# A change to a kernel

A Trainium2 kernel in raw Bass. Each change is traced through the code before it is run; then its result is given, and at the end why.

## The inputs

From the reference program:

~~~python
kernel_name = 'mk_gnn_resnorm_d1_gnn_r32_e8a216'
_drawn_inputs = setup_inputs
def setup_inputs(seed: int=0):
    np.random.seed(seed)
    _w = jnp.asarray
    def _rec_inputs():
        import jax
        import jax.numpy as jnp
        _gk = jax.random.key(seed)
        x = -0.0005121 + 1.001 * jax.random.normal(jax.random.fold_in(_gk, 1), (3125, 64), jnp.float32)
        _s = jax.random.randint(jax.random.fold_in(_gk, 2), (25000,), 0, 3125, jnp.int32)
        _d = jax.random.randint(jax.random.fold_in(_gk, 3), (25000,), 0, 3125, jnp.int32)
        _loop = jnp.arange(3125, dtype=jnp.int32)
        src = jnp.concatenate([_s, _d, _loop])
        dst = jnp.concatenate([_d, _s, _loop])
        _o = jnp.argsort(dst, stable=True)
        src = src[_o]
        dst = dst[_o]
        edge_weight1 = jax.random.uniform(jax.random.fold_in(_gk, 12), (53125, 1), jnp.float32, 0.0, 0.999999)
        return (x, src, dst, edge_weight1)
    x, src, dst, edge_weight1 = _rec_inputs()
    def _L0_gnn_setup():
        import jax, jax.numpy as jnp
        import numpy as np
        N_NODES = 50000
        N_EDGES = 25000
        NODE_NF = 64
        HIDDEN_NF = 128
        def _linear_params(key, fan_in, fan_out):
            kw, kb = jax.random.split(key)
            bound = 1.0 / np.sqrt(fan_in)
            W = jax.random.uniform(kw, (fan_in, fan_out), minval=-bound, maxval=bound, dtype=jnp.float32)
            b = jax.random.uniform(kb, (fan_out,), minval=-bound, maxval=bound, dtype=jnp.float32)
            return (W, b)
        key = jax.random.key(seed)
        ks = jax.random.split(key, 8)
        h = jax.random.normal(ks[0], (N_NODES, NODE_NF), dtype=jnp.float32)
        row = jax.random.randint(ks[1], (N_EDGES,), 0, N_NODES)
        col = jax.random.randint(ks[2], (N_EDGES,), 0, N_NODES)
        dist = jax.random.uniform(ks[3], (N_EDGES, 1), dtype=jnp.float32)
        eW1, eb1 = _linear_params(ks[4], 2 * NODE_NF + 1, HIDDEN_NF)
        eW2, eb2 = _linear_params(ks[5], HIDDEN_NF, HIDDEN_NF)
        nW1, nb1 = _linear_params(ks[6], HIDDEN_NF + NODE_NF, HIDDEN_NF)
        nW2, nb2 = _linear_params(ks[7], HIDDEN_NF, NODE_NF)
        return {'h': h, 'row': row, 'col': col, 'dist': dist, 'eW1': eW1, 'eb1': eb1, 'eW2': eW2, 'eb2': eb2, 'nW1': nW1, 'nb1': nb1, 'nW2': nW2, 'nb2': nb2}
    _L0_gnn_all = _L0_gnn_setup()
    _L0_gnn_in = {k: v for k, v in _L0_gnn_all.items() if k in ('eW1', 'eb1', 'eW2', 'eb2', 'nW1', 'nb1', 'nW2', 'nb2')}
    del _L0_gnn_all
    return {'x': x, 'src': src, 'dst': dst, 'edge_weight1': edge_weight1, 'L0_gnn_eW1': _L0_gnn_in['eW1'], 'L0_gnn_eb1': _L0_gnn_in['eb1'], 'L0_gnn_eW2': _L0_gnn_in['eW2'], 'L0_gnn_eb2': _L0_gnn_in['eb2'], 'L0_gnn_nW1': _L0_gnn_in['nW1'], 'L0_gnn_nb1': _L0_gnn_in['nb1'], 'L0_gnn_nW2': _L0_gnn_in['nW2'], 'L0_gnn_nb2': _L0_gnn_in['nb2']}
def setup_inputs(seed=0):
    import zlib
    import numpy as np
    out = dict(_drawn_inputs(seed))
    spreads = {}
    factors = {'edge_weight1': 39.441, 'L0_gnn_nb1': 4.257}
    for name, (base, spread) in spreads.items():
        noise = np.random.default_rng([zlib.crc32(name.encode()), seed]).standard_normal(out[name].shape)
        drawn = base * np.exp(spread * noise) if base else spread * noise
        out[name] = jnp.asarray(drawn.astype(out[name].dtype))
    for name, factor in factors.items():
        out[name] = (out[name] * factor).astype(out[name].dtype)
    return out
~~~

## The kernel

This version passes the check below. Parts that the changes do not touch are left out, as marked.

~~~python
from contextlib import ExitStack
import concourse.bass as bass
from concourse import mybir
F32 = mybir.dt.float32
BF16 = mybir.dt.bfloat16
I32 = mybir.dt.int32
ALU = mybir.AluOpType
ACT = mybir.ActivationFunctionType
AX = mybir.AxisListType
ENG = mybir.EngineType
NODES, NF, HID = 3125, 64, 128
EDGES = 53125
LO = 125
WIN = NODES // LO
EP = 125
ECOL = EDGES // EP
SLOT = 128
GT = 4
SPLITS = 3
EPS = 1e-5
ROUND = 1.5 * 2.0 ** 23
LOAD = [50, 30, 40, 46, 52, 52, 52, 52, 51]
CHUNKS = len(LOAD)
COL0 = [sum(LOAD[:k]) for k in range(CHUNKS)]
EVEN = [n + n % 2 for n in LOAD]
LEFT = WIN * (SLOT - 1)
def full_tiles(k):
    n = (EP * LOAD[k] + (LEFT if k else 0)) // SLOT
    return n + 1 - n % 2
FULL = [full_tiles(k) for k in range(CHUNKS)]
COLS = [n + WIN for n in FULL]
SURE = [-(-(EP * sum(LOAD[:k + 1]) - LEFT) // SLOT) for k in range(CHUNKS)]
FLUSH = EDGES // SLOT
TILES = FLUSH + WIN
GROUPS = TILES // GT
TABLE = 512
CMAX, NMAX, BATCH = max(COLS), max(EVEN), 6
V = 4
HALF = WIN // 2 + 1
WSPLIT = [(0, HALF), (HALF, WIN)]
RING = 6
ENC = 8192
TAG = 1 << 29
assert sum(LOAD) == ECOL and TILES % GT == 0 and all(n % 2 == 0 for n in LOAD[:-1]) and V * CMAX <= 512
assert all(EP * COL0[k] // SLOT + FULL[k] <= TABLE for k in range(CHUNKS)) and EP * max(LOAD) + SLOT <= 8000
def chunk_of(g):
    for k in range(CHUNKS):
        if GT * (g + 1) <= SURE[k]:
            return k
    return CHUNKS - 1
def batches(k):
    return [(a, min(BATCH, LOAD[k] - a)) for a in range(0, LOAD[k], BATCH)]
MATCH, SCAN, TOTAL, OFFSET, SUM, SLOTS, DEST, WINDOW, SORT, READ, CARRY, CLOSE, ENCODE, NODE_X, RESIDUAL = (
    "match", "scan", "total", "offset", "sum", "slots", "dest", "window", "sort", "read", "carry", "close", "encode",
    "node_x", "residual")
VECTOR, TENSOR = {}, {}
def at(table, step, *parts):
    table.setdefault(step, []).extend(parts)
def sorts(k, *steps):
    for i, s in enumerate(steps):
        at(VECTOR, s, (SORT, k, i))
        at(TENSOR, s, (SORT, k, i))
    assert len(steps) == len(batches(k))
def plan():
    at(TENSOR, 0, (CARRY, 1, 0))
    sorts(1, 1, 1, 1, 2, 2)
    at(TENSOR, 2, (CLOSE, 1, 0))
    at(VECTOR, 3, (READ, 1, 0), (ENCODE, 2, 0), (MATCH, 2, 0), (SCAN, 2, 0), (SCAN, 2, 1), (TOTAL, 2, 0))
    at(TENSOR, 6, (CARRY, 2, 0))
    at(TENSOR, 5, (OFFSET, 2, 0))
    at(VECTOR, 5, (OFFSET, 2, 0), (SUM, 2, 0))
    at(TENSOR, 6, (DEST, 2, 0))
    at(VECTOR, 6, (SUM, 2, 1), (SLOTS, 2, 0))
    at(VECTOR, 7, (DEST, 2, 0))
    at(TENSOR, 7, (WINDOW, 2, 0))
    at(VECTOR, 8, (WINDOW, 2, 0))
    sorts(2, 8, 8, 8, 9, 9, 10, 10)
    at(TENSOR, 10, (CLOSE, 2, 0))
    at(VECTOR, 10, (ENCODE, 3, 0), (MATCH, 3, 0))
    at(VECTOR, 11, (READ, 2, 0), (SCAN, 3, 0), (SCAN, 3, 1), (TOTAL, 3, 0))
    at(TENSOR, 12, (OFFSET, 3, 0))
    at(VECTOR, 12, (ENCODE, 4, 0))
    at(VECTOR, 13, (OFFSET, 3, 0), (SUM, 3, 0))
    at(TENSOR, 13, (CARRY, 3, 0))
    at(TENSOR, 14, (DEST, 3, 0))
    at(VECTOR, 14, (SUM, 3, 1), (SLOTS, 3, 0), (DEST, 3, 0))
    at(TENSOR, 14, (WINDOW, 3, 0))
    at(VECTOR, 15, (WINDOW, 3, 0))
    sorts(3, 15, 15, 16, 16, 17, 17, 18, 18)
    at(TENSOR, 18, (CLOSE, 3, 0))
    at(VECTOR, 19, (READ, 3, 0))
    for k in range(4, CHUNKS):
        a = 17 + 12 * (k - 4)
        at(VECTOR, a - 2, (MATCH, k, 0))
        at(VECTOR, a - 1, (SCAN, k, 0))
        at(VECTOR, a, (SCAN, k, 1), (TOTAL, k, 0))
        at(TENSOR, a, (OFFSET, k, 0))
        at(VECTOR, a + 2, (OFFSET, k, 0))
        at(TENSOR, a + 2, (DEST, k, 0))
        at(VECTOR, a + 3, (SUM, k, 0))
        at(VECTOR, a + 4, (DEST, k, 0))
        at(TENSOR, a + 4, (WINDOW, k, 0))
        at(VECTOR, a + 5, (SUM, k, 1))
        at(TENSOR, a + 6, (CARRY, k, 0))
        at(VECTOR, a + 6, (WINDOW, k, 0), (SLOTS, k, 0))
        steps = [23, 23, 24, 25, 25, 26, 27, 27, 28] if k == 4 else list(range(a + 6, a + 6 + len(batches(k))))
        sorts(k, *steps)
        last = steps[-1]
        at(TENSOR, last, (CLOSE, k, 0))
        at(VECTOR, last + 2, (READ, k, 0))
    for n in range(6):
        at(TENSOR, 84 + 2 * n, (NODE_X, n, 0))
    for i in range(4):
        at(VECTOR, 85 + 2 * i, (RESIDUAL, 0, i))
plan()
assert all((READ, k, 0) in sum((VECTOR.get(s, []) for s in range(SURE[k - 1] // GT - 1)), []) for k in range(1, CHUNKS))
CODED = {0: (0, COL0[1]), 1: (COL0[1], COL0[2]), 2: (COL0[2], COL0[3]), 3: (COL0[3], COL0[4]), 4: (COL0[4], ECOL)}
CODED_STEP = {4: 2, 12: 3, 14: 4}
CARRY_AT = {s: k for s, parts in TENSOR.items() for name, k, i in parts if name == CARRY}
BAT0 = [sum(len(batches(j)) for j in range(k)) for k in range(CHUNKS)]
FLUSH_GROUP = FLUSH // GT
SPANS = [(max(0, GT * n - FLUSH % GT), GT * n + GT - FLUSH % GT) for n in range(TILES // GT - FLUSH_GROUP)]
assert SPANS[-1][1] == WIN
PAIRS = [(b, min(b + 2, WIN)) for b in range(0, WIN, 2)]
PAIR_SPANS = [(a, min(a + 4, len(PAIRS))) for a in range(0, len(PAIRS), 4)]
PARTS = [(s, b, min(b + 4, WIN)) for s in range(1, SPLITS) for b in range(0, WIN, 4)]
USE_PQ = len(PAIR_SPANS)
USE_PARTS = USE_PQ + len(PAIRS)
USES = USE_PARTS + len(PARTS)
def part_use(s, b1):
    if s == 0:
        return USE_PQ + (b1 + 1) // 2 - 1
    return USE_PARTS + PARTS.index((s, (b1 - 1) // 4 * 4, b1))
OUT_SPANS = [(0, SPANS[1][1])] + SPANS[2:]
OUTS = len(OUT_SPANS)
LAST_SPLIT = [(0, 13), (13, 21), (21, WIN)]
ACT_SQUARES = (0, 1, 3)
ROWS = [(0, 112), (112, LO)]
def build(nc, x, src, dst, edge_weight, eW1, eb1, eW2, eb2, nW1, nb1, nW2, nb2, out):
    with ExitStack() as ctx:
        def sb(name, shape, dt=F32):
            return ctx.enter_context(nc.sbuf_tensor(name, shape, dt))
        def ps(name, shape, dt=F32):
            return ctx.enter_context(nc.psum_tensor(name, shape, dt))
        def sem(name):
            return ctx.enter_context(nc.semaphore(name))
        q_table = nc.dram_tensor("q_table", [NODES, HID], F32).ap()
# ... lines 148 to 161 left out
        before = sb("before", [128, 128])
# ... lines 163 to 168 left out
        bw_part = sb("bw_part", [SPLITS, 2, SPLITS, HID], BF16)
# ... lines 170 to 180 left out
        p_table = sb("p_table", [128, WIN, SPLITS, HID], BF16)
        agg = [sb(f"agg{i}", [HID, NODES]) for i in range(2)]
        src_i = sb("src_i", [EP, ECOL], I32)
# ... lines 184 to 243 left out
        dest_ps = [t[0:V * WIN, 64:65] for t in flat_ps]
        upto_ps = [t[0:WIN, 66:67] for t in flat_ps]
        window_ps = [t[0:1, 128:256] for t in flat_ps]
        pre_ps = [ps(f"pre_ps{i}", [128, 512]) for i in range(2)]
        e_ps = [ps(f"e_ps{i}", [128, 512]) for i in range(2)]
        seg_ps = ps("seg_ps", [128, 512])
        y_banks = [e_ps[1], turn_ps, pre_ps[0], e_ps[0], turn_ps, pre_ps[0]]
        hid_banks = [flat_ps[0], flat_ps[1]] * 3 + [pre_ps[1]]
        work_ps = [pre_ps[0], pre_ps[1], e_ps[0], e_ps[1]]
        names = ("src_in dst_in w_landed x_in w1_in b2_in_sem w2_in nodes_in iotas_ready fills_ready zeros_ready "
                 "v_done ident_ready consts_ready agg_clear work_ready work_read wc_in "
                 "b2_ps_ready b2_copied q_stored enc_ready load_ready "
                 "totals_ready offsets_ready dest_ready dests_ready upto_ready window_ready window_read rest_ready restT_ready "
                 "to_ready hots_ready sort_mm sorted_ready index_ready sort_read w_split w_full w_parted "
                 "hot_ready w_placed hotT_ps_ready hotT_ready hot32_ready pre_ready h1_ready e_ready e2_ready seg_ready "
                 "agg_added agg_whole hx_ps_ready hx_ready x_centred hid_ps_ready hid_summed hid_ready y_ready y_read ln_var ln_squares ln_sd ln_done out_stored").split()
        (src_in, dst_in, w_landed, x_in, w1_in, b2_in_sem, w2_in, nodes_in, iotas_ready, fills_ready, zeros_ready,
         v_done, ident_ready, consts_ready, agg_clear, work_ready, work_read, wc_in,
         b2_ps_ready, b2_copied, q_stored, enc_ready, load_ready,
         totals_ready, offsets_ready, dest_ready, dests_ready, upto_ready, window_ready, window_read, rest_ready, restT_ready,
         to_ready, hots_ready, sort_mm, sorted_ready, index_ready, sort_read, w_split, w_full, w_parted,
         hot_ready, w_placed, hotT_ps_ready, hotT_ready, hot32_ready, pre_ready, h1_ready, e_ready, e2_ready, seg_ready,
         agg_added, agg_whole, hx_ps_ready, hx_ready, x_centred, hid_ps_ready, hid_summed, hid_ready, y_ready, y_read, ln_var, ln_squares, ln_sd, ln_done, out_stored) = (
            sem(n) for n in names)
        rows_in = [sem(f"rows_in{i}") for i in range(RING)]
        HOTS = 1 + V
        FILLS = 7
        def table(t, t0, n, width):
            flat = t[:].rearrange("p t e -> p (t e)")
            at = slice(t0 * width, (t0 + n) * width) if isinstance(t0, int) else bass.ds(t0 * width, n * width)
            return flat[:, at].rearrange("p (t e) -> p t e", e=width)
        def windows_of(t, n):
            b0, b1 = SPANS[n]
            return t[:, 0:(b1 - b0) * LO].rearrange("p (b l) -> p b l", b=b1 - b0)
        block = ctx.enter_context(nc.Block())
        @block.sync
        def _(sp):
            for a, b in ROWS:
                sp.dma_start(src_i[a:b, :], src.rearrange("(p t) -> p t", p=EP)[a:b, :]).then_inc(src_in, 16)
            for a, b in ROWS:
                sp.dma_start(w_in[a:b, :], edge_weight.rearrange("(p t) o -> p (t o)", p=EP)[a:b, :]).then_inc(w_landed, 16)
            for a, b in ROWS:
                sp.dma_start(dst_i[a:b, :], dst.rearrange("(p t) -> p t", p=EP)[a:b, :]).then_inc(dst_in, 16)
            sp.dma_start(eb1_sb[:], eb1.rearrange("(f a) -> f a", a=1)).then_inc(w2_in, 16)
            sp.dma_start(bw_in[:, 0, :], eb2.rearrange("(a f) -> a f", a=1)).then_inc(b2_in_sem, 16)
            sp.dma_start(bw_in[:, 1, :], eW1[2 * NF:2 * NF + 1, :]).then_inc(b2_in_sem, 16)
            sp.dma_start(w2_sb[:], eW2).then_inc(w2_in, 16)
            for e in range(2):
                sp.dma_start(n1x_sb[NF * e:NF * e + NF, e, :], nW1[0:NF, :]).then_inc(nodes_in, 16)
            sp.dma_start(n1a_sb[:], nW1[NF:NF + HID, :]).then_inc(nodes_in, 16)
            sp.dma_start(nb1_sb[:], nb1.rearrange("(f a) -> f a", a=1)).then_inc(nodes_in, 16)
            sp.dma_start(n2_sb[:], nW2).then_inc(nodes_in, 16)
            sp.dma_start(nb2_sb[:], nb2.rearrange("(a f) -> a f", a=1).to_broadcast([LO, NF])).then_inc(nodes_in, 16)
            q_rows_out = q_table.rearrange("(p b) f -> p b f", b=WIN)
            for n0, n1 in ((0, 7), (7, len(PAIRS))):
                sp.wait_ge(work_read, USE_PQ + n1)
                b0, b1 = PAIRS[n0][0], PAIRS[n1 - 1][1]
                for a, b in ROWS:
                    sp.dma_start(q_rows_out[a:b, b0:b1, :], q_sb[a:b, b0:b1, :]).then_inc(q_stored, 16)
            sp.wait_ge(b2_copied, SPLITS)
            sp.dma_start(p_table[LO:128].rearrange("p b s f -> p b (s f)"),
                         bw_part[:, 1].rearrange("p s f -> p (s f)").unsqueeze(1).to_broadcast([SPLITS, WIN, SPLITS * HID])) \
                .then_inc(wc_in, 16)
            for i, (b0, b1) in enumerate(LAST_SPLIT):
                sp.wait_ge(ln_done, i + 1)
                for a, b in ROWS:
                    sp.dma_start(out.rearrange("(p b) f -> p b f", b=WIN)[a:b, b0:b1, :],
                                 yc[a:b, b0:b1, :]).then_inc(out_stored, 16)
            sp.wait_ge(out_stored, 32 * len(LAST_SPLIT))
        @block.scalar
        def _(act):
            A = nc.scalar
            for a, b in ROWS:
                act.dma_start(x_sb[a:b, :], x.rearrange("(p b) f -> p (b f)", b=WIN)[a:b, :]).then_inc(x_in, 16)
            for e in range(2):
                act.dma_start(w1_sb[NF * e:NF * e + NF, :, e, :],
                              eW1[0:2 * NF, :].rearrange("(q p) f -> p q f", q=2)).then_inc(w1_in, 16)
            def clear(t):
                A.activation(t[:], ones[:, 0:1].to_broadcast([HID, NODES]), ACT.Copy, scale=0.0).then_inc(agg_clear, 1)
            act.wait_ge(fills_ready, 1)
            clear(agg[0])
            def twice(values):
                return values.unsqueeze(2).to_broadcast([EP, values.shape[1], 2])
            def high(t, a, b):
                return t[:, a:b].bitcast(BF16).rearrange("p (c e) -> p c e", e=2)[:, :, 1]
            def load_twice(v, a, b):
                t = w_in if v == 0 else enc_i[:, v - 1, :]
                A.activation(load[:, a:b, v, :], twice(high(t, a, b)), ACT.Copy).then_inc(load_ready, 1)
            def load_coded(k):
                act.wait_ge(enc_ready, k + 1)
                for v in range(1, V):
                    load_twice(v, *CODED[k])
            def split_weights(k):
                n, c = FULL[k], COLS[k]
                bank = sort_ps[k % 2]
                act.wait_ge(sort_read, k + 1)
                where = [(starts(k) if k else 0, n, slice(0, n))]
                if k == CHUNKS - 1:
                    where.append((FLUSH, WIN, slice(n, c)))
                parts = [bank[:, 0, :], w_rest[:, 1, :], w_rest[:, 2, :]]
                for s in range(SPLITS):
                    if s == 1:
                        act.wait_ge(w_split, k + 1)
                    for t0, size, cols in where:
                        if cols.start:
                            last.then_inc(w_full, 1)
                            act.wait_ge(w_full, s + 1)
                        last = A.activation(table(w_parts, t0, size, SPLITS)[:, :, s], parts[s][:, cols], ACT.Copy)
                    if s == 0 and k < CHUNKS - 1:
                        A.activation(rest[:], bank[:, :, n:n + WIN], ACT.Copy).then_inc(rest_ready, 1)
                last.then_inc(w_parted, 1)
            def starts(k):
                return nc.values_load_multi_w_load_instructions(
                    queue_i[0:1, k:k + 1], engines=(ENG.Activation,), min_val=0, max_val=EP * COL0[k] // SLOT,
                    skip_runtime_bounds_check_because="no more full tiles than edges / 128")[1][0]
            for n, (q0, q1) in enumerate(PAIR_SPANS):
                act.wait_ge(work_ready, n + 1)
                r = 2 * NF if 2 * q1 <= WIN else NF
                A.activation(xT[0:r, q0:q1, :],
                             work_ps[n % 4][0:r, 0:(q1 - q0) * LO].rearrange("p (b l) -> p b l", b=q1 - q0),
                             ACT.Copy).then_inc(work_read, 1)
            for q, (b0, b1) in enumerate(PAIRS):
                n = b1 - b0
                act.wait_ge(work_ready, USE_PQ + q + 1)
                both = work_ps[(USE_PQ + q) % 4][0:LO, 0:2 * n * HID].rearrange("p (q b f) -> p q b f", q=2, b=n)
                A.activation(p_table[0:LO, b0:b1, 0, :], both[:, 0], ACT.Copy)
                A.activation(q_sb[:, b0:b1, :], both[:, 1], ACT.Copy).then_inc(work_read, 1)
                if q == 2:
                    act.wait_ge(w_landed, 32)
                    load_twice(0, 0, ECOL)
                if q == 6:
                    load_coded(0)
            for s in range(SPLITS):
                act.wait_ge(b2_ps_ready, s + 1)
                A.activation(bw_part[:, :, s, :], seg_ps[0:SPLITS, 0:2 * HID].rearrange("p (a f) -> p a f", a=2), ACT.Copy).then_inc(b2_copied, 1)
            act.wait_ge(b2_ps_ready, SPLITS + 1)
            A.activation(b2_rows[:], seg_ps[0:SPLITS, 2 * HID:3 * HID].unsqueeze(1).to_broadcast([SPLITS, GT, HID]),
                         ACT.Copy).then_inc(b2_copied, 1)
            clear(agg[1])
            for i, (s, b0, b1) in enumerate(PARTS):
                act.wait_ge(work_ready, USE_PARTS + i + 1)
                A.activation(p_table[0:LO, b0:b1, s, :],
                             work_ps[(USE_PARTS + i) % 4][0:LO, 0:(b1 - b0) * HID].rearrange("p (b f) -> p b f", b=b1 - b0),
                             ACT.Copy).then_inc(work_read, 1)
                if i == 8:
                    split_weights(0)
            act.wait_ge(w2_in, 32)
            def place_weights(g):
                act.wait_ge(hot_ready, g + 1)
                if g == 0 or chunk_of(g) != chunk_of(g - 1):
                    act.wait_ge(w_parted, chunk_of(g) + 1)
                A.activation(hot[:, g % 3, :, LO:128], w_parts[:, GT * g:GT * g + GT, :], ACT.Copy).then_inc(w_placed, 1)
            def convert(g):
                if g >= 4:
                    act.wait_ge(seg_ready, g - 3)
                A.activation(hot32[:, g % 4], hot[:, g % 3, :, 0:LO], ACT.Copy).then_inc(hot32_ready, 1)
            def turned(g):
                act.wait_ge(hotT_ps_ready, g + 1)
                if g >= 2:
                    act.wait_ge(pre_ready, g - 1)
                if g in CARRY_AT:
                    A.activation(restT[:], restT_ps, ACT.Copy).then_inc(restT_ready, 1)
                A.activation(hotT[:, g % 2, :], hotT_ps, ACT.Copy).then_inc(hotT_ready, 1)
            def silu1(m):
                act.wait_ge(pre_ready, m + 1)
                if m >= 2:
                    act.wait_ge(e_ready, m - 1)
                A.activation(h1[:, m % 2, :], pre_ps[m % 2][:], ACT.Silu, bias=eb1_sb[:, 0:1]).then_inc(h1_ready, 1)
            def silu2(m):
                act.wait_ge(e_ready, m + 1)
                if m >= 2:
                    act.wait_ge(seg_ready, m - 1)
                A.activation(e2[:, m % 2, :], e_ps[m % 2][:], ACT.Silu).then_inc(e2_ready, 1)
            def node_x(n):
                b0, b1 = SPANS[n]
                act.wait_ge(hx_ps_ready, n + 1)
                act.wait_ge(q_stored, 64)
                A.activation(hx[:, b0 * LO:b1 * LO], hid_banks[n][:, 0:(b1 - b0) * LO], ACT.Copy).then_inc(hx_ready, 1)
            def hidden(n):
                b0, b1 = SPANS[n]
                if n == 0:
                    act.wait_ge(nodes_in, 96)
                if n < 6:
                    act.wait_ge(hid_summed, n + 1)
# ... lines 428 to 431 left out
                if n >= 5:
                    act.wait_ge(y_ready, n - 4)
                A.activation(hT[:, n % 4, 0:(b1 - b0) * LO] if n else hT_first[:], before_silu[:, 0:(b1 - b0) * LO], ACT.Silu,
                             bias=nb1_sb[:, 0:1]).then_inc(hid_ready, 1)
            def squares(i):
# ... lines 437 to 441 left out
            def deviation(i):
                b0, b1 = LAST_SPLIT[i]
                act.wait_ge(ln_var, sum(OUT_SPANS[j][1] - OUT_SPANS[j][0] for j in ACT_SQUARES if OUT_SPANS[j][1] <= b1))
                act.wait_ge(ln_squares, sum(1 for j in range(OUTS) if j not in ACT_SQUARES and OUT_SPANS[j][1] <= b1))
                A.activation(stat[:, 2, b0:b1], stat[:, 1, b0:b1], ACT.Sqrt, bias=eps_sb[:, 0:1],
                             scale=1.0 / NF).then_inc(ln_sd, 1)
            place_weights(0)
            turned(0)
            convert(0)
            load_coded(1)
            for m in range(GROUPS):
                if m >= 1:
                    silu2(m - 1)
                for name, k, i in VECTOR.get(m - 1, ()):
                    if name == READ:
                        split_weights(k)
                if m + 1 < GROUPS:
                    place_weights(m + 1)
                silu1(m)
                if m + 1 < GROUPS:
                    turned(m + 1)
                    convert(m + 1)
                if m in CODED_STEP:
                    load_coded(CODED_STEP[m])
                for name, n, i in TENSOR.get(m, ()):
                    if name == NODE_X:
                        node_x(n)
# ... lines 469 to 478 left out
            hidden(6)
            act.wait_ge(fills_ready, FILLS)
            deviation(0)
            squares(3)
# ... lines 483 to 485 left out
        def _(pool):
            P = nc.gpsimd
            P.iota(part_i[:], pattern=[[0, 1]], base=0, channel_multiplier=1).then_inc(iotas_ready, 1)
            P.iota(iota_i[:], pattern=[[1, 512]], base=0, channel_multiplier=0).then_inc(iotas_ready, 1)
            P.iota(dest_i[:], pattern=[[128, V], [1, WIN]], base=0, channel_multiplier=0).then_inc(iotas_ready, 1)
            fills = [(ones[:], 1.0), (ones3[:], 1.0), (run_prev[:], 0.0), (carried[:], 0.0), (win_b[:, ECOL:ECOL + 1], -1.0),
                     (queue_f[:], 0.0), (eps_sb[:], EPS)]
            zeros = [(w1_sb[NF:2 * NF, :, 0, :], 0.0), (w1_sb[0:NF, :, 1, :], 0.0), (xT[NF:2 * NF, len(PAIRS) - 1, :], 0.0),
                     (n1x_sb[NF:2 * NF, 0, :], 0.0), (n1x_sb[0:NF, 1, :], 0.0)]
            P.memset(fills[0][0], 1.0).then_inc(fills_ready, 1)
            pool.wait_ge(fills_ready, 1)
            for n, (t, value) in enumerate(zeros):
                pool.wait_ge(zeros_ready, n)
                P.memset(t, value).then_inc(zeros_ready, 1)
            pool.wait_ge(zeros_ready, len(zeros))
            for n, (t, value) in enumerate(fills):
                if n:
                    pool.wait_ge(fills_ready, n)
                    P.memset(t, value).then_inc(fills_ready, 1)
            pool.wait_ge(q_stored, 64)
            for g in range(GROUPS):
                if g == 0 or chunk_of(g) != chunk_of(g - 1):
                    pool.wait_ge(index_ready, chunk_of(g) + 1)
                if g >= RING:
                    pool.wait_ge(pre_ready, g - RING + 1)
                for j in range(GT):
                    P.indirect_dma_start(
                        q_rows[:, g % RING, j, :], None, q_table,
                        bass.IndirectOffsetOnAxis(ap=q_index[:, GT * g + j:GT * g + j + 1], axis=0)
                    ).then_inc(rows_in[g % RING], 16)
        @block.tensor
        def _(pe):
            def mm(o, lhsT, rhs, start, stop, **kw):
                return nc.tensor.matmul(o, lhsT, rhs, start=start, stop=stop, **kw)
            def sort(k, i):
                c, n = COLS[k], BAT0[k] + i
                a, m = batches(k)[i]
                if i == 0:
                    pe.wait_ge(window_read, k + 1)
                pe.wait_ge(hots_ready, HOTS * n + HOTS)
                for b in range(m):
                    last = mm(sort_ps[k % 2][:, :, 0:c], row_hot[:, n % 2, b, :], load_hot[:, n % 2, b, :, 0:c],
                              a + b == 0, k == 0 and a + b == LOAD[k] - 1)
                last.then_inc(sort_mm, 1)
            def part(name, k, i):
                if name == OFFSET:
                    pe.wait_ge(totals_ready, k + 1)
                    mm(earlier_ps[k % 2], before[0:EP, 0:EP], total[:], True, True)
                    mm(all_ps[k % 2], ones[0:EP, 0:EP], total[:], True, True).then_inc(offsets_ready, 1)
                elif name == DEST:
                    pe.wait_ge(dest_ready, k + 1)
                    mm(upto_ps[k % 2], tiles_upto[0:1, :], ones[0:1, 0:1], True, True)
                    mm(dest_ps[k % 2], dest_row[:].rearrange("p v b -> p (v b)"), ones[0:1, 0:1], True, True).then_inc(dests_ready, 1)
                elif name == WINDOW:
                    pe.wait_ge(upto_ready, k + 1)
                    mm(window_ps[k % 2][:, 0:FULL[k]], ones[0:WIN - 1, 0:1], ge[0:WIN - 1, 0:FULL[k]], True, True) \
                        .then_inc(window_ready, 1)
                elif name == SORT:
                    sort(k, i)
                elif name == CLOSE:
                    pe.wait_ge(to_ready, k)
                    pe.wait_ge(restT_ready, k)
                    mm(sort_ps[k % 2][:, :, 0:COLS[k]], restT[:], dest_hot[:, :, 0:COLS[k]], False, True) \
                        .then_inc(sorted_ready, 1)
                elif name == NODE_X:
                    node_x(k)
            pe.wait_ge(x_in, 32)
            pe.wait_ge(ident_ready, 1)
            for n, (q0, q1) in enumerate(PAIR_SPANS):
                for q in range(q0, q1):
                    b0, b1 = PAIRS[q]
                    last = nc.tensor.transpose(work_ps[n % 4][0:(b1 - b0) * NF, (q - q0) * LO:(q - q0 + 1) * LO],
                                               x_sb[:, b0 * NF:b1 * NF], ident_f[0:LO, 0:LO])
                last.then_inc(work_ready, 1)
            pe.wait_ge(w1_in, 32)
            pe.wait_ge(zeros_ready, 3)
            for q, (b0, b1) in enumerate(PAIRS):
                n = b1 - b0
                pe.wait_ge(work_read, max(q // 4, USE_PQ + q - 4) + 1)
                mm(work_ps[(USE_PQ + q) % 4][0:LO, 0:2 * n * HID].rearrange("p (q b f) -> p q b f", q=2, b=n),
                   xT[0:n * NF, q, :], w1_sb[0:n * NF, :, 0:n, :], True, True).then_inc(work_ready, 1)
                if q == 3:
                    pe.wait_ge(consts_ready, 1)
                    pe.wait_ge(fills_ready, FILLS)
                    part(OFFSET, 0, 0)
                if q == 8:
                    part(DEST, 0, 0)
            def p_part(i):
                s, b0, b1 = PARTS[i]
                u = USE_PARTS + i
                o = work_ps[u % 4][0:LO, 0:(b1 - b0) * HID]
                pe.wait_ge(work_read, max(u - 4, part_use(s - 1, b1)) + 1)
                for b in range(b0, b1, 2):
                    n = min(2, b1 - b)
                    mm(o[:, (b - b0) * HID:(b - b0 + n) * HID], xT[0:n * NF, b // 2, :],
                       w1_sb[0:n * NF, 0, 0:n, :].rearrange("p b f -> p (b f)"), b == b0, False)
                for t in range(s):
                    last = mm(o, minus_b[0:LO, 0:LO], p_table[0:LO, b0:b1, t, :], False, t == s - 1)
                last.then_inc(work_ready, 1)
            parts = iter(range(len(PARTS)))
            def p_parts(n):
                for _ in range(n):
                    p_part(next(parts))
            pe.wait_ge(b2_in_sem, 32)
            for s in range(SPLITS):
                if s:
                    pe.wait_ge(b2_copied, s)
                last = mm(seg_ps[0:SPLITS, 0:2 * HID], ones[0:1, 0:SPLITS], bw_in[:].rearrange("p a f -> p (a f)"), True, s == 0)
                for t in range(s):
                    last = mm(seg_ps[0:SPLITS, 0:2 * HID], minus_b[0:SPLITS, 0:SPLITS], bw_part[:, :, t, :], False, t == s - 1)
                last.then_inc(b2_ps_ready, 1)
            pe.wait_ge(b2_copied, SPLITS)
            for s in range(SPLITS):
                last = mm(seg_ps[0:SPLITS, 2 * HID:3 * HID], pick_b[:, SPLITS * s:SPLITS * (s + 1)], bw_part[:, 0, s, :],
                          s == 0, s == SPLITS - 1)
            last.then_inc(b2_ps_ready, 1)
            part(WINDOW, 0, 0)
            p_parts(3)
            for i in range(len(batches(0))):
                sort(0, i)
                if i in (3, 6):
                    p_parts(1)
            def turn(g):
                pe.wait_ge(w_placed, g + 1)
                if g >= 1:
                    pe.wait_ge(hotT_ready, g)
                for j in range(GT):
                    last = nc.tensor.transpose(hotT_ps[:, j * 128:(j + 1) * 128], hot[:, g % 3, j, :], ident_b[:])
                if g in CARRY_AT:
                    pe.wait_ge(rest_ready, CARRY_AT[g])
                    last = nc.tensor.transpose(restT_ps, rest[:].rearrange("p v b -> p (v b)"), ident_b[:])
                last.then_inc(hotT_ps_ready, 1)
            p_flat = p_table[:].rearrange("p b s f -> p (b s f)")
            def first_layer(m):
                if m == 0 or chunk_of(m) != chunk_of(m - 1):
# ... lines 621 to 662 left out
            def node_x(n):
                pe.wait_ge(w_parted, CHUNKS)
                pe.wait_ge(nodes_in, 96)
                pe.wait_ge(zeros_ready, 5)
                if n >= 2:
                    pe.wait_ge(hx_ready, n - 1)
                x_part(n, True).then_inc(hx_ps_ready, 1)
# ... lines 670 to 679 left out
            def node_out(i):
# ... lines 681 to 685 left out
                if i >= 4:
                    pe.wait_ge(y_read, i - 2)
                for b in range(b0, b1):
                    at = b - SPANS[n][0]
                    h = hT_first[:] if at < 0 else hT[:, n % 4, at * LO:(at + 1) * LO]
                    last = mm(y_banks[i][0:LO, (b - b0) * NF:(b - b0 + 1) * NF], h, n2_sb[:], True, True)
                last.then_inc(y_ready, 1)
            p_parts(3)
            part(OFFSET, 1, 0)
            p_parts(2)
            part(DEST, 1, 0)
            p_parts(4)
            part(WINDOW, 1, 0)
            pe.wait_ge(work_read, USES)
            pe.wait_ge(wc_in, 16)
            pe.wait_ge(b2_copied, SPLITS + 1)
            pe.wait_ge(w2_in, 32)
            turn(0)
            for m in range(GROUPS):
                first_layer(m)
                if m >= 1:
                    segment(m - 1)
                if m + 1 < GROUPS:
                    turn(m + 1)
                for name, k, i in TENSOR.get(m, ()):
                    if name != CARRY:
                        part(name, k, i)
                if m == GROUPS - 1:
                    pe.wait_ge(y_read, 1)
# ... lines 715 to 730 left out
        def _(dve):
            D = nc.vector
            steps = [0]
            def mark(ins):
                steps[0] += 1
                ins.then_inc(v_done, 1)
                return steps[0]
            def done(step):
                dve.wait_ge(v_done, step)
            def then(ins):
                done(mark(ins))
            dve.wait_ge(iotas_ready, 3)
            mark(D.tensor_copy(part_f[:], part_i[:]))
            then(D.tensor_copy(iota_f[:], iota_i[:]))
# ... lines 745 to 756 left out
            def nodes(a, b):
                then(D.tensor_copy(node_f[:, a:b], src_i[:, a:b]))
                then(D.tensor_scalar(lo_t[:, a:b], node_f[:, a:b], 1.0 / WIN, -(WIN // 2) / WIN, ALU.mult, ALU.add))
                then(D.tensor_scalar(lo_f[:, a:b], lo_t[:, a:b], ROUND, -ROUND, ALU.add, ALU.add))
                then(D.scalar_tensor_tensor(win_b[:, a:b], lo_f[:, a:b], -float(WIN), node_f[:, a:b], ALU.mult, ALU.add))
# ... lines 762 to 769 left out
            added, picked, scanned = {}, {}, {}
            def part(name, k, i):
                if name == RESIDUAL:
                    residual(i)
# ... lines 774 to 868 left out
            def residual(i):
                wide = [LO, WIN, NF]
                if i == 0:
                    dve.wait_ge(nodes_in, 96)
                    then(D.tensor_tensor(yc, yc, nb2_sb[:].unsqueeze(1).to_broadcast(wide), ALU.add))
                    then(D.tensor_reduce(n2_sum[:], n2_sb[:], AX.X, ALU.add))
# ... lines 875 to 889 left out
            def pairs(ap):
                return ap.rearrange("p v (a b) -> p v a b", b=2)
            def sort(k, i):
                c, n = COLS[k], BAT0[k] + i
                a, m = batches(k)[i]
                q, c0 = n % 2, COL0[k] + a
                if n >= 2:
                    dve.wait_ge(sort_mm, n - 1)
                if i == 0:
                    dve.wait_ge(load_ready, 1 + (V - 1) * (min(k, 4) + 1))
                def iota(width):
                    return iota0_b[0:EP, 0:width].rearrange("p (a b) -> p a b", b=2).unsqueeze(1) \
                        .to_broadcast([EP, m, width // 2, 2])
                def each(t, width):
                    return t.unsqueeze(2).to_broadcast([EP, m, width // 2, 2])
                made = mark(D.tensor_tensor(pairs(col_hot[:, q, 0:m, 0:c]), iota(c), each(col2[:, a:a + m, :], c), ALU.is_equal))
                D.tensor_tensor(pairs(row_hot[:, q, 0:m, :]), iota(SLOT), each(row2[:, a:a + m, :], SLOT),
                                ALU.is_equal).then_inc(hots_ready, 1)
                done(made)
                for v in range(V):
                    D.tensor_tensor(pairs(load_hot[:, q, 0:m, v, 0:c]), pairs(col_hot[:, q, 0:m, 0:c]),
                                    each(load[:, c0:c0 + m, v, :], c), ALU.mult).then_inc(hots_ready, 1)
            def read_sorted(k):
                n, c = FULL[k], COLS[k]
                bank = sort_ps[k % 2]
                bits = [bank[:, v, 0:c].bitcast(I32) for v in range(V)]
                where = [(queue(k), n, slice(0, n))]
                if k == CHUNKS - 1:
                    where.append((FLUSH, WIN, slice(n, c)))
                else:
                    c = n
                if k == 0:
                    dve.wait_ge(sort_mm, len(batches(0)))
                else:
                    dve.wait_ge(sorted_ready, k)
                    dve.wait_ge(w_parted, k)
                for t0, size, cols in where:
                    at = slice(t0, t0 + size) if isinstance(t0, int) else bass.ds(t0, size)
                    ins = D.tensor_scalar(q_index[:, at], bits[1][:, cols], 16, 0xFFF,
                                          ALU.logical_shift_right, ALU.bitwise_and)
                    if cols != where[-1][2]:
                        then(ins)
                ins.then_inc(index_ready, 1)
                mark(D.tensor_scalar(lo_i[:, 0:c], bits[3][:, 0:c], 16, 0xFFF, ALU.logical_shift_right, ALU.bitwise_and))
                then(D.tensor_scalar(low_i[:, 0:c], bits[2][:, 0:c], 12, 0xFFF0, ALU.logical_shift_right, ALU.bitwise_and))
                then(D.scalar_tensor_tensor(low_i[:, 0:c], lo_i[:, 0:c], 15, low_i[:, 0:c], ALU.bitwise_and, ALU.bitwise_or))
                mark(D.tensor_scalar(lo_i[:, 0:c], lo_i[:, 0:c], 4, None, ALU.logical_shift_right))
                then(D.tensor_tensor(w_i[:, 0:c], low_i[:, 0:c], bits[0][:, 0:c], ALU.bitwise_or))
                D.tensor_tensor(w_rest[:, 0, 0:c], w_i[:, 0:c].bitcast(F32), bank[:, 0, 0:c], ALU.subtract).then_inc(sort_read, 1)
                for t0, size, cols in where:
                    if cols.start:
                        done(left)
                    left = mark(D.tensor_copy(table(lo2, t0, size, 2), lo_i[:, cols].unsqueeze(2).to_broadcast([128, size, 2])))
                dve.wait_ge(sort_read, k + 1)
                then(D.tensor_scalar(w_rest[:, 1, 0:c].bitcast(I32), w_rest[:, 0, 0:c].bitcast(I32), 16, 16,
                                     ALU.logical_shift_right, ALU.logical_shift_left))
                done(left)
                D.tensor_tensor(w_rest[:, 2, 0:c], w_rest[:, 0, 0:c], w_rest[:, 1, 0:c], ALU.subtract).then_inc(w_split, 1)
                dve.wait_ge(w_split, k + 1)
            def one_hots(g):
                if g >= 3:
                    dve.wait_ge(hotT_ps_ready, g - 2)
                    dve.wait_ge(hot32_ready, g - 2)
                D.tensor_tensor(pairs(hot[:, g % 3]),
                                iota1_b[:].rearrange("p (a b) -> p a b", b=2).unsqueeze(1).to_broadcast([128, GT, 64, 2]),
                                lo2[:, GT * g:GT * g + GT, :].unsqueeze(2).to_broadcast([128, GT, 64, 2]),
                                ALU.is_equal).then_inc(hot_ready, 1)
            def add_segments(m):
                if m <= FLUSH_GROUP:
# ... lines 959 to 962 left out
                    for j in range(GT):
                        if m * GT + j >= 2:
                            dve.wait_ge(agg_added, m * GT + j - 1)
                        o = agg[j % 2][:, bass.ds(windows[j], LO)]
                        D.tensor_tensor(o, o, seg_ps[:, j * LO:(j + 1) * LO], ALU.add).then_inc(agg_added, 1)
                else:
                    dve.wait_ge(agg_whole, m - FLUSH_GROUP + 1)
                    dve.wait_ge(seg_ready, m + 1)
                    for j in range(GT):
                        o = agg[0][:, (GT * m + j - FLUSH) * LO:(GT * m + j - FLUSH + 1) * LO]
                        D.tensor_tensor(o, o, seg_ps[:, j * LO:(j + 1) * LO], ALU.add).then_inc(agg_added, 1)
            def merge(n):
                b0, b1 = SPANS[n]
                dve.wait_ge(agg_added, GT * (FLUSH_GROUP + 1))
                o = agg[0][:, b0 * LO:b1 * LO]
                D.tensor_tensor(o, o, agg[1][:, b0 * LO:b1 * LO], ALU.add).then_inc(agg_whole, 1)
# ... lines 979 to 1001 left out
            def scale(i):
                b0, b1 = LAST_SPLIT[i]
                dve.wait_ge(ln_sd, i + 1)
                then(D.reciprocal(stat[:, 0, b0:b1], stat[:, 2, b0:b1]))
                D.tensor_tensor(yc[:, b0:b1, :], yc[:, b0:b1, :],
                                stat[:, 0, b0:b1].unsqueeze(2).to_broadcast([LO, b1 - b0, NF]), ALU.mult).then_inc(ln_done, 1)
            dve.wait_ge(fills_ready, FILLS)
            dve.wait_ge(src_in, 32)
            nodes(*CODED[0])
            for name, i in ((MATCH, 0), (SCAN, 0), (SCAN, 1), (TOTAL, 0)):
                part(name, 0, i)
            dve.wait_ge(w_landed, 32)
            dve.wait_ge(dst_in, 32)
            encode(*CODED[0])
            for name, i in ((OFFSET, 0), (SUM, 0), (SUM, 1), (DEST, 0), (SLOTS, 0), (SORT, 0), (SORT, 1), (WINDOW, 0)):
                part(name, 0, i)
            for i in range(2, len(batches(0))):
                sort(0, i)
            read_sorted(0)
            one_hots(0)
            for name, i in ((ENCODE, 0), (MATCH, 0), (SCAN, 0), (SCAN, 1), (TOTAL, 0), (OFFSET, 0), (SUM, 0), (DEST, 0), (SUM, 1),
                            (SLOTS, 0), (WINDOW, 0)):
                part(name, 1, i)
            dve.wait_ge(agg_clear, 2)
            for m in range(GROUPS):
                if m >= 2:
                    add_segments(m - 2)
                if m + 1 < GROUPS:
                    one_hots(m + 1)
                for name, k, i in VECTOR.get(m, ()):
                    part(name, k, i)
                n = m - FLUSH_GROUP - 2
                if n == 0:
# ... lines 1035 to 1053 left out
_INS = ["x", "src", "dst", "edge_weight1", "L0_gnn_eW1", "L0_gnn_eb1", "L0_gnn_eW2", "L0_gnn_eb2",
        "L0_gnn_nW1", "L0_gnn_nb1", "L0_gnn_nW2", "L0_gnn_nb2"]
def kernel(**inputs):
# ... lines 1057 to 1062 left out
    for name in _INS:
        a = _np.ascontiguousarray(inputs[name])
        arrays[f"in_{name}_dram"] = a
        args.append(nc.dram_tensor(f"in_{name}_dram", a.shape, _mybir.dt.from_np(a.dtype), kind="ExternalInput").ap())
    args.append(nc.dram_tensor("out_0_dram", (NODES, NF), _mybir.dt.float32, kind="ExternalOutput").ap())
# ... lines 1068 to 1071 left out
~~~

## The check

Each version is built for the chip and then run in the instruction-level simulator with its race detector on. The run must end, and the outputs must be finite and agree with the reference within bounds. A version can fail by a data race, a semaphore race, a deadlock, NaN or inf, wrong values, a read of memory that it has not written, or a refusal by the build. The simulator fills memory that was never written with NaN and refuses most reads of bytes that still belong to an earlier tile. The race detector takes semaphore waits and drains, with what follows from them, as order. Queue order serves between TensorE's matmuls and transposes, except in the row-tile case below; on another engine it does not order a compute instruction's write after an earlier compute instruction's read, whatever the distance. It also counts as data races, when nothing orders them, two engines on one PSUM bank and 32-partition quadrant, reads included; two matmuls from different row tiles of one tiling mode into one bank and quadrant; and two Pool instructions in which different Q7 cores both read or both write the same 16 partitions, the cores being counted from each operand's start partition. A wait on an engine's compute instruction covers its earlier compute instructions. Most reads of SBUF or PSUM bytes last written under another tensor's name are refused, padding included.

## Change 1, to the kernel above

~~~diff
--- before.py
+++ after.py
@@ -63,34 +63,31 @@
     assert len(steps) == len(batches(k))
 def plan():
     at(TENSOR, 0, (CARRY, 1, 0))
-    sorts(1, 1, 1, 1, 2, 2)
-    at(TENSOR, 2, (CLOSE, 1, 0))
-    at(VECTOR, 3, (READ, 1, 0), (ENCODE, 2, 0), (MATCH, 2, 0), (SCAN, 2, 0), (SCAN, 2, 1), (TOTAL, 2, 0))
-    at(TENSOR, 6, (CARRY, 2, 0))
-    at(TENSOR, 5, (OFFSET, 2, 0))
-    at(VECTOR, 5, (OFFSET, 2, 0), (SUM, 2, 0))
-    at(TENSOR, 6, (DEST, 2, 0))
-    at(VECTOR, 6, (SUM, 2, 1), (SLOTS, 2, 0))
-    at(VECTOR, 7, (DEST, 2, 0))
-    at(TENSOR, 7, (WINDOW, 2, 0))
-    at(VECTOR, 8, (WINDOW, 2, 0))
-    sorts(2, 8, 8, 8, 9, 9, 10, 10)
-    at(TENSOR, 10, (CLOSE, 2, 0))
-    at(VECTOR, 10, (ENCODE, 3, 0), (MATCH, 3, 0))
-    at(VECTOR, 11, (READ, 2, 0), (SCAN, 3, 0), (SCAN, 3, 1), (TOTAL, 3, 0))
-    at(TENSOR, 12, (OFFSET, 3, 0))
-    at(VECTOR, 12, (ENCODE, 4, 0))
-    at(VECTOR, 13, (OFFSET, 3, 0), (SUM, 3, 0))
-    at(TENSOR, 13, (CARRY, 3, 0))
-    at(TENSOR, 14, (DEST, 3, 0))
-    at(VECTOR, 14, (SUM, 3, 1), (SLOTS, 3, 0), (DEST, 3, 0))
-    at(TENSOR, 14, (WINDOW, 3, 0))
-    at(VECTOR, 15, (WINDOW, 3, 0))
-    sorts(3, 15, 15, 16, 16, 17, 17, 18, 18)
-    at(TENSOR, 18, (CLOSE, 3, 0))
-    at(VECTOR, 19, (READ, 3, 0))
+    sorts(1, 0, 0, 1, 1, 1)
+    at(TENSOR, 1, (CLOSE, 1, 0))
+    at(VECTOR, 2, (READ, 1, 0), (ENCODE, 2, 0), (MATCH, 2, 0), (SCAN, 2, 0), (SCAN, 2, 1), (TOTAL, 2, 0))
+    at(TENSOR, 2, (OFFSET, 2, 0))
+    at(VECTOR, 3, (OFFSET, 2, 0), (SUM, 2, 0), (SUM, 2, 1))
+    at(TENSOR, 3, (DEST, 2, 0))
+    at(VECTOR, 4, (DEST, 2, 0), (SLOTS, 2, 0))
+    at(TENSOR, 4, (WINDOW, 2, 0))
+    at(TENSOR, 5, (CARRY, 2, 0))
+    sorts(2, 4, 4, 5, 5, 6, 6, 6)
+    at(VECTOR, 4, (WINDOW, 2, 0))
+    at(TENSOR, 6, (CLOSE, 2, 0))
+    at(VECTOR, 7, (READ, 2, 0), (ENCODE, 3, 0), (MATCH, 3, 0), (SCAN, 3, 0), (SCAN, 3, 1), (TOTAL, 3, 0))
+    at(TENSOR, 7, (OFFSET, 3, 0))
+    at(VECTOR, 8, (OFFSET, 3, 0), (SUM, 3, 0), (SUM, 3, 1))
+    at(TENSOR, 8, (DEST, 3, 0))
+    at(VECTOR, 9, (DEST, 3, 0), (SLOTS, 3, 0), (ENCODE, 4, 0))
+    at(TENSOR, 9, (WINDOW, 3, 0))
+    at(TENSOR, 10, (CARRY, 3, 0))
+    sorts(3, 10, 10, 11, 11, 12, 12, 13, 13)
+    at(VECTOR, 10, (WINDOW, 3, 0))
+    at(TENSOR, 13, (CLOSE, 3, 0))
+    at(VECTOR, 14, (READ, 3, 0))
     for k in range(4, CHUNKS):
-        a = 17 + 12 * (k - 4)
+        a = 15 + 12 * (k - 4)
         at(VECTOR, a - 2, (MATCH, k, 0))
         at(VECTOR, a - 1, (SCAN, k, 0))
         at(VECTOR, a, (SCAN, k, 1), (TOTAL, k, 0))
@@ -103,7 +100,7 @@
         at(VECTOR, a + 5, (SUM, k, 1))
         at(TENSOR, a + 6, (CARRY, k, 0))
         at(VECTOR, a + 6, (WINDOW, k, 0), (SLOTS, k, 0))
-        steps = [23, 23, 24, 25, 25, 26, 27, 27, 28] if k == 4 else list(range(a + 6, a + 6 + len(batches(k))))
+        steps = [21, 21, 22, 23, 23, 24, 25, 25, 26] if k == 4 else list(range(a + 6, a + 6 + len(batches(k))))
         sorts(k, *steps)
         last = steps[-1]
         at(TENSOR, last, (CLOSE, k, 0))
@@ -115,7 +112,7 @@
 plan()
 assert all((READ, k, 0) in sum((VECTOR.get(s, []) for s in range(SURE[k - 1] // GT - 1)), []) for k in range(1, CHUNKS))
 CODED = {0: (0, COL0[1]), 1: (COL0[1], COL0[2]), 2: (COL0[2], COL0[3]), 3: (COL0[3], COL0[4]), 4: (COL0[4], ECOL)}
-CODED_STEP = {4: 2, 12: 3, 14: 4}
+CODED_STEP = {3: 2, 8: 3, 10: 4}
 CARRY_AT = {s: k for s, parts in TENSOR.items() for name, k, i in parts if name == CARRY}
 BAT0 = [sum(len(batches(j)) for j in range(k)) for k in range(CHUNKS)]
 FLUSH_GROUP = FLUSH // GT
@@ -278,12 +275,15 @@
         block = ctx.enter_context(nc.Block())
         @block.sync
         def _(sp):
-            for a, b in ROWS:
-                sp.dma_start(src_i[a:b, :], src.rearrange("(p t) -> p t", p=EP)[a:b, :]).then_inc(src_in, 16)
+            def nodes_in_part(c0, c1):
+                for a, b in ROWS:
+                    sp.dma_start(src_i[a:b, c0:c1], src.rearrange("(p t) -> p t", p=EP)[a:b, c0:c1]).then_inc(src_in, 16)
+            nodes_in_part(*CODED[0])
             for a, b in ROWS:
                 sp.dma_start(w_in[a:b, :], edge_weight.rearrange("(p t) o -> p (t o)", p=EP)[a:b, :]).then_inc(w_landed, 16)
             for a, b in ROWS:
                 sp.dma_start(dst_i[a:b, :], dst.rearrange("(p t) -> p t", p=EP)[a:b, :]).then_inc(dst_in, 16)
+            nodes_in_part(COL0[1], ECOL)
             sp.dma_start(eb1_sb[:], eb1.rearrange("(f a) -> f a", a=1)).then_inc(w2_in, 16)
             sp.dma_start(bw_in[:, 0, :], eb2.rearrange("(a f) -> a f", a=1)).then_inc(b2_in_sem, 16)
             sp.dma_start(bw_in[:, 1, :], eW1[2 * NF:2 * NF + 1, :]).then_inc(b2_in_sem, 16)
@@ -373,20 +373,28 @@
                     load_twice(0, 0, ECOL)
                 if q == 6:
                     load_coded(0)
+            def copy_part(i):
+                s, b0, b1 = PARTS[i]
+                act.wait_ge(work_ready, USE_PARTS + i + 1)
+                A.activation(p_table[0:LO, b0:b1, s, :],
+                             work_ps[(USE_PARTS + i) % 4][0:LO, 0:(b1 - b0) * HID].rearrange("p (b f) -> p b f", b=b1 - b0),
+                             ACT.Copy).then_inc(work_read, 1)
             for s in range(SPLITS):
+                if s:
+                    copy_part(s - 1)
                 act.wait_ge(b2_ps_ready, s + 1)
-                A.activation(bw_part[:, :, s, :], seg_ps[0:SPLITS, 0:2 * HID].rearrange("p (a f) -> p a f", a=2), ACT.Copy).then_inc(b2_copied, 1)
+                A.activation(bw_part[:, :, s, :], seg_ps[0:SPLITS, 0:2 * HID].rearrange("p (a f) -> p a f", a=2),
+                             ACT.Copy).then_inc(b2_copied, 1)
             act.wait_ge(b2_ps_ready, SPLITS + 1)
             A.activation(b2_rows[:], seg_ps[0:SPLITS, 2 * HID:3 * HID].unsqueeze(1).to_broadcast([SPLITS, GT, HID]),
                          ACT.Copy).then_inc(b2_copied, 1)
             clear(agg[1])
-            for i, (s, b0, b1) in enumerate(PARTS):
-                act.wait_ge(work_ready, USE_PARTS + i + 1)
-                A.activation(p_table[0:LO, b0:b1, s, :],
-                             work_ps[(USE_PARTS + i) % 4][0:LO, 0:(b1 - b0) * HID].rearrange("p (b f) -> p b f", b=b1 - b0),
-                             ACT.Copy).then_inc(work_read, 1)
-                if i == 8:
+            for i in range(2, len(PARTS)):
+                copy_part(i)
+                if i == 7:
                     split_weights(0)
+                if i == 9:
+                    load_coded(1)
             act.wait_ge(w2_in, 32)
             def place_weights(g):
                 act.wait_ge(hot_ready, g + 1)
@@ -448,7 +456,6 @@
             place_weights(0)
             turned(0)
             convert(0)
-            load_coded(1)
             for m in range(GROUPS):
                 if m >= 1:
                     silu2(m - 1)
@@ -586,24 +593,25 @@
             def p_parts(n):
                 for _ in range(n):
                     p_part(next(parts))
+            part(WINDOW, 0, 0)
             pe.wait_ge(b2_in_sem, 32)
             for s in range(SPLITS):
                 if s:
+                    p_parts(1)
                     pe.wait_ge(b2_copied, s)
                 last = mm(seg_ps[0:SPLITS, 0:2 * HID], ones[0:1, 0:SPLITS], bw_in[:].rearrange("p a f -> p (a f)"), True, s == 0)
                 for t in range(s):
                     last = mm(seg_ps[0:SPLITS, 0:2 * HID], minus_b[0:SPLITS, 0:SPLITS], bw_part[:, :, t, :], False, t == s - 1)
                 last.then_inc(b2_ps_ready, 1)
+            sort(0, 0)
             pe.wait_ge(b2_copied, SPLITS)
             for s in range(SPLITS):
                 last = mm(seg_ps[0:SPLITS, 2 * HID:3 * HID], pick_b[:, SPLITS * s:SPLITS * (s + 1)], bw_part[:, 0, s, :],
                           s == 0, s == SPLITS - 1)
             last.then_inc(b2_ps_ready, 1)
-            part(WINDOW, 0, 0)
-            p_parts(3)
-            for i in range(len(batches(0))):
+            for i in range(1, len(batches(0))):
                 sort(0, i)
-                if i in (3, 6):
+                if i in (1, 3, 5, 7):
                     p_parts(1)
             def turn(g):
                 pe.wait_ge(w_placed, g + 1)
@@ -692,10 +700,11 @@
                 last.then_inc(y_ready, 1)
             p_parts(3)
             part(OFFSET, 1, 0)
-            p_parts(2)
+            p_parts(1)
             part(DEST, 1, 0)
-            p_parts(4)
+            p_parts(1)
             part(WINDOW, 1, 0)
+            p_parts(3)
             pe.wait_ge(work_read, USES)
             pe.wait_ge(wc_in, 16)
             pe.wait_ge(b2_copied, SPLITS + 1)
@@ -1019,6 +1028,7 @@
                 sort(0, i)
             read_sorted(0)
             one_hots(0)
+            dve.wait_ge(src_in, 64)
             for name, i in ((ENCODE, 0), (MATCH, 0), (SCAN, 0), (SCAN, 1), (TOTAL, 0), (OFFSET, 0), (SUM, 0), (DEST, 0), (SUM, 1),
                             (SLOTS, 0), (WINDOW, 0)):
                 part(name, 1, i)
~~~

### Trace

1. The diff, hunk by hunk.
 - `plan()`: chunks 1 to 3 move to earlier steps, and chunks 4 and up start at a=15 instead of 17. `CODED_STEP` becomes {3:2, 8:3, 10:4}.
 - SP: `src_i` is loaded in two column parts, [0,50) first and [50,425) after the weights and `dst`. All four DMAs increment `src_in`.
 - ACT: `copy_part(0)` and `copy_part(1)` go between the `b2` copies. `split_weights(0)` moves to after part 7, and `load_coded(1)` to after part 9.
 - PE: WINDOW 0 precedes the `b2` loop, `sort(0, 0)` sits inside that section, and `p_parts` is redistributed.
 - DVE: `dve.wait_ge(src_in, 64)` is added before chunk 1.

2. Plan, carries and closes. CARRY 1 at step 0, CARRY 2 at 5, CARRY 3 at 10.
 - READ 1 is at VECTOR 2, so ACT runs `split_weights(1)` at m=3 and raises `rest_ready` to 2. `turn(5)` runs at PE m=4 and waits `rest_ready` 2, which ACT reaches without needing `turn(5)`.
 - READ 2 is at 7, so ACT reaches `rest_ready` 3 at m=8. `turn(10)` runs at m=9.
 - CLOSE 2 at 6 follows `turned(5)`, and CLOSE 3 at 13 follows `turned(10)`. The carries close.

3. Does a sort wait on loads that come later on ACT? `sort(k, 0)` waits `load_ready` 1+3·(min(k,4)+1).
 - Chunk 1 at step 0 needs 7: 1+3 from the pair loop and 3 from `load_coded(1)`, now before the main loop.
 - Chunk 2 at step 4 needs 10, from ACT m=3 after ENCODE 2 at VECTOR 2.
 - Chunk 3 at step 10 needs 13, from ACT m=8 after ENCODE 3 at 7.
 - Chunk 4 at step 21 needs 16, from ACT m=10 after ENCODE 4 at 9. All precede.

4. In VECTOR 4 the sorts are listed before (WINDOW, 2, 0). Can that lock up? PE's `sort(2, 0)` waits `window_read` 3, which that WINDOW presumably raises; the body of `part` is left out. BAT0[2]=9+5=14, so DVE's `sort(2, 0)` waits `sort_mm` 13 and `sort(2, 1)` waits 14, that is batches 0 to 13, all of chunks 0 and 1. Neither needs a chunk 2 matmul, so DVE reaches WINDOW. Step 10 has the same two-batch shape with BAT0[3]=21: waits of 20 and 21. No cycle.

5. The p parts. PARTS holds 2·7=14. PE now issues 2 in the `b2` loop, 4 at i=1,3,5,7, then 3+1+1+3=8: 14 in all. ACT copies 0, 1, then 2 to 13: 14.
 - Before `split_weights(0)`, ACT needs part 7, which PE issues in `p_parts(3)` (parts 6, 7, 8) after every chunk 0 sort.
 - `sort_read` 1 comes from `read_sorted(0)`, which needs only `sort_mm` 9.
 - ACT's part 9 is issued on PE after OFFSET 1, and DVE reaches TOTAL 1 after `read_sorted(0)`. `load_coded(1)` then waits `enc_ready` 2 from ENCODE 1, which precedes OFFSET 1 on DVE.
 - Part 2 waits `work_read` no later than u-4, an already copied use. No wait loop shows.

6. The `b2` section. PE's s=1 trip issues part 0, then waits `b2_copied` 1. ACT at s=0 copies `bw_part` first, then takes part 0, then waits `b2_ps_ready` 2. The order agrees. `sort(0, 0)` on PE waits `window_read` 1 and hots; WINDOW 0 is already issued, and DVE's chunk 0 work needs `load_ready` 4, which ACT gave in the pair loop. `seg_ps` is rewritten only after `b2_copied`, so no reader is exposed.

7. The split load of `src_i`. Does the first wait identify the first part? The code issues, on SP with no wait between:
 `nodes_in_part(*CODED[0])`: two DMAs of rows 0–112 and 112–125, columns 0–50, each `.then_inc(src_in, 16)`;
 two of `w_in`, two of `dst_i`;
 `nodes_in_part(COL0[1], ECOL)`: two more DMAs, columns 50–425, also `.then_inc(src_in, 16)`.
 So `src_in` can climb to 64 with four DMAs in flight. DVE runs `dve.wait_ge(src_in, 32)` and then `nodes(*CODED[0])`, which reads `src_i[:, 0:50]`.

8. Does queue order close it? The Trainium skill's DMA page states that completion is not FIFO per issuing engine, and that two DMAs in flight sharing one semaphore can fill each other's count. The row split makes this concrete: a 112-row DMA uses k=16 and a 13-row DMA uses k=13, where the sequencer posts the missing 3 at once. A value of 32 can therefore be 16 from a first-part DMA plus 16 from a second-part DMA, or a mixture, while some columns 0–50 have not landed.

9. Does anything else hold the later pair back? SP's first wait is `sp.wait_ge(work_read, USE_PQ + n1)`, which comes after all these loads. Nothing makes SP wait for DVE's `src_in` 32 before the third DMA. `w_landed` and `dst_in` are different semaphores and SP does not wait on them. DVE's later wait of 64 is the full total, so it is sound for chunk 1 and onwards, but it does not cover the earlier read.

10. A contrast with other printed DMA waits: `w_landed` 32, `dst_in` 32, `x_in` 32, `w2_in` 32, `nodes_in` 96 and `q_stored` 64 are each the whole total of their increments. `rows_in` is reused, but its next issue is gated by `pre_ready`. Before the change `src_in` 32 was also the total; the change makes it a partial count. The finding stands.

11. Weighing. The plan moves, part counts and ACT/PE reordering close on printed lines, apart from bodies left out. The fault is `dve.wait_ge(src_in, 32)`: four concurrent DMA increments can meet it in different combinations, whatever the schedule. It is also the first `src_in` wait on DVE. Its data consequence, an unordered read of `src_i[:, 0:50]` against the loading DMAs, is secondary to the ambiguous wait. The forecast is that the detector reports a semaphore race on `src_in`, with a data race on `src_i` as the less likely first report.

Verdict before the run: it fails with a semaphore race (chance of passing: 5 in 100).

### Result

The version failed with a semaphore race.

~~~text
SemaphoreRace: DVE (I-16590) waits for semaphore $100 src_in >= 32, which can be met by SP (I-52) (incremented it to 16), SP (I-53) (incremented it to 32) and also by SP (I-58) (incremented it to 48), SP (I-59) (incremented it to 64): on hardware the wait may pass after either.
~~~

## Trying a fix

Steps 7 to 9 found this: DVE's `src_in` >= 32 counts I-52 and I-53, the columns 0 to 50, yet I-58 and I-59, the columns 50 to 425, may supply it too. The later pair needs its own semaphore.

~~~diff
--- before.py
+++ after.py
@@ -264,4 +264,5 @@
             sem(n) for n in names)
         rows_in = [sem(f"rows_in{i}") for i in range(RING)]
+        src_rest_in = sem("src_rest_in")
         HOTS = 1 + V
         FILLS = 7
@@ -276,13 +277,13 @@
         @block.sync
         def _(sp):
-            def nodes_in_part(c0, c1):
+            def nodes_in_part(c0, c1, landed):
                 for a, b in ROWS:
-                    sp.dma_start(src_i[a:b, c0:c1], src.rearrange("(p t) -> p t", p=EP)[a:b, c0:c1]).then_inc(src_in, 16)
-            nodes_in_part(*CODED[0])
+                    sp.dma_start(src_i[a:b, c0:c1], src.rearrange("(p t) -> p t", p=EP)[a:b, c0:c1]).then_inc(landed, 16)
+            nodes_in_part(*CODED[0], src_in)
             for a, b in ROWS:
                 sp.dma_start(w_in[a:b, :], edge_weight.rearrange("(p t) o -> p (t o)", p=EP)[a:b, :]).then_inc(w_landed, 16)
             for a, b in ROWS:
                 sp.dma_start(dst_i[a:b, :], dst.rearrange("(p t) -> p t", p=EP)[a:b, :]).then_inc(dst_in, 16)
-            nodes_in_part(COL0[1], ECOL)
+            nodes_in_part(COL0[1], ECOL, src_rest_in)
             sp.dma_start(eb1_sb[:], eb1.rearrange("(f a) -> f a", a=1)).then_inc(w2_in, 16)
             sp.dma_start(bw_in[:, 0, :], eb2.rearrange("(a f) -> a f", a=1)).then_inc(b2_in_sem, 16)
@@ -1029,5 +1030,5 @@
             read_sorted(0)
             one_hots(0)
-            dve.wait_ge(src_in, 64)
+            dve.wait_ge(src_rest_in, 32)
             for name, i in ((ENCODE, 0), (MATCH, 0), (SCAN, 0), (SCAN, 1), (TOTAL, 0), (OFFSET, 0), (SUM, 0), (DEST, 0), (SUM, 1),
                             (SLOTS, 0), (WINDOW, 0)):
~~~

Each semaphore now receives exactly two increments of 16, and each wait for 32 is its whole total, so no later DMA can stand in for an earlier one. Both waits precede the reads of their columns. One more semaphore is a small cost. The remaining risk is a fault that the first one hid in the moved plan, where DVE, PE and ACT share buffers in bodies left out; the printed orders of sorts, carries and p parts close. Chance of passing: 77 in 100.

The patched version passed the check.

The run confirms, in the simulator (the patched version was not run on a chip), that the split load is sound once `src_rest_in` counts the second pair. The patch cures the fault: both parts may still be in flight together, and no part of the change is given up beyond one further semaphore. The moved plan passed only as a whole, so no single hunk of it is proven alone. That both waits precede the reads of their columns rests in part on left-out lines, since the calls of `nodes` for the later columns are not printed; the pass bears it out in the simulator. That the later pair needs its own semaphore is too strict: a first wait on DVE for `src_in` >= 64, or a wait on SP for `src_in` >= 32 before the later pair is issued, would also remove this race, though neither was run.

## Why change 1 failed

An increment that a wait does not count is safe if it is ordered after the wait or after the increments the wait counts; here it was ordered after neither. The Trainium skill's DMA page states that completion is not FIFO per issuing engine. Before the change, two DMAs made up the whole total. A chip could give wrong values: `nodes(*CODED[0])` could read columns that have not landed.

The trace in hindsight. The trace's verdict was right, and steps 7 to 9 decided it.

Step 8's engine counts hold: 112 rows give 16, 13 rows give 13, leaving 3 posted at once.

Step 4 rested on the left-out body of `part`. The pass of the patched version, which changes only the semaphore, settles for the simulator the doubts about deadlock and ordering in steps 2 to 6.

To carry over. When one DMA load is split into parts that are waited for separately, check whether any wait on their shared semaphore is below its full total while the increment of a later part is ordered neither after that wait nor after the increments it counts; then give each separately awaited part its own semaphore, wait for the full total, or issue the later part only after a wait for the earlier one.
